# A change to a kernel

A Trainium2 kernel in raw Bass. Each change is traced through the code before it is run; then its result is given, and at the end why.

## The inputs

The reference program's inputs, by name, type and shape:

~~~text
x: float32 [4, 512, 512]
ctx_512: float32 [4, 512, 128]
L0_xattn_W0: float32 [8, 128, 64]
L0_xattn_a_self0: float32 [8, 64]
L0_xattn_a_neigh0: float32 [8, 64]
L0_xattn_b0: float32 [8, 64]
L0_xattn_W1: float32 [8, 512, 64]
L0_xattn_a_self1: float32 [8, 64]
L0_xattn_a_neigh1: float32 [8, 64]
L0_xattn_b1: float32 [8, 64]
L0_ffn_gate_w: float32 [64, 512]
L0_ffn_gate_up_proj: float32 [64, 512, 384]
L0_ffn_down_proj: float32 [64, 192, 512]
L0_ffn_shared_gate_w: float32 [384, 512]
L0_ffn_shared_up_w: float32 [384, 512]
L0_ffn_shared_down_w: float32 [512, 384]
~~~

## The kernel

This version passes the check below. Parts that the changes do not touch are left out, as marked.

~~~python
from contextlib import ExitStack
import concourse.bass as bass
import concourse.mybir as mybir
F32 = mybir.dt.float32
U32 = mybir.dt.uint32
I32 = mybir.dt.int32
F16 = mybir.dt.float16
ALU = mybir.AluOpType
ACT = mybir.ActivationFunctionType
AX_X = mybir.AxisListType.X
P = 128
B, N, D = 4, 512, 512
FIN, H, O = 128, 8, 64
T = B * N
NT = T // P
TB = N // P
KC = D // P
E, TOPK, CAP = 64, 6, 128
I = 192
IH = I // 2
SI = 2 * I
SC = SI // P
ROW = D + E
# ... lines 24 to 33 stand in the diff
EG = E // 8
ROUND = 12582912.0
FORCE_GENERAL = False
def due(value):
# ... lines 38 to 44 left out
def allocate(nc, ctx, k):
    def sb(name, shape, dt=F32):
        return ctx.enter_context(nc.sbuf_tensor(name, shape, dt))
    k.x = sb("x", [P, NT, D])
    k.ident = sb("ident", [P, P])
    k.ones = sb("ones", [P, P])
    k.flag = sb("flag", [1, 1], I32)
    k.gateT = sb("gateT", [P, KC, E])
    k.upT = sb("upT", [P, KC, 2 * SI])
    k.downT = sb("downT", [P, SC, D])
    k.mhalf = sb("mhalf", [P, NT])
# ... lines 56 to 61 left out
    k.pick_a = sb("pick_a", [P, (2 * SLO - 1) * SHI], F16)
    k.pick_z = sb("pick_z", [P, (2 * SLO - 1) * SHI], F16)
# ... lines 64 to 67 left out
def main_block(nc, k, a):
    with ExitStack() as ctx:
        def sb(name, shape, dt=F32):
            return ctx.enter_context(nc.sbuf_tensor(name, shape, dt))
        def sem(name):
            return ctx.enter_context(nc.semaphore(name))
# ... lines 74 to 86 left out
        sumsq = sb("sumsq", [P, NT])
        gap = sb("gap", [P, NT])
        rowstat = sb("rowstat", [P, 2])
        small = sb("small", [H, 5, O])
        bounds = sb("bounds", [H, 8])
# ... lines 92 to 98 left out
        table = sb("table", [P, E], U32)
        token_of = sb("token_of", [P, E])
        spare = sb("spare", [P, E])
        spare2 = sb("spare2", [P, E])
# ... lines 103 to 106 left out
        with ExitStack() as first:
# ... lines 108 to 123 left out
            cross = at("cross", [P, EG, SLO, 8], F16)
# ... lines 125 to 156 left out
        y = sb("y", [P, YB, D])
        shid = [shid0, shid1]
        nodes_in = [sem(f"nodes_in{b}") for b in range(B)]
        x_in = [sem(f"x_in{b}") for b in range(B)]
        w0_in, b0_in, small_in, w1_in, b1_in, raw_in = (sem(s) for s in ("w0_in", "b0_in", "small_in", "w1_in", "b1_in", "raw_in"))
        consts, vch, pch = sem("consts"), sem("vch"), sem("pch")
        node_ready, top_ready, ix_ready = (sem(s) for s in ("node_ready", "top_ready", "ix_ready"))
        node2_in = [sem(f"node2_in{j}") for j in range(2)]
        node_stored = [sem(f"node_stored{b}") for b in range(B)]
        feat_out = [sem(f"feat_out{t}") for t in range(TB)]
        picked_in = [sem(f"picked_in{t}") for t in range(TB)]
        turn_done, turn_sb = sem("turn_done"), sem("turn_sb")
        l1_done, l1_exp, h1_ready = (sem(s) for s in ("l1_done", "l1_exp", "h1_ready"))
        l2_done, s2_ready, l2_exp, z2_ready, x2_ready = (sem(s) for s in ("l2_done", "s2_ready", "l2_exp", "z2_ready", "x2_ready"))
        absw_done, colsum_done, colsum_read = (sem(s) for s in ("absw_done", "colsum_done", "colsum_read"))
        abs_small, abs_nodes, squared, sq_ready, sq_rstd = (
            sem(s) for s in ("abs_small", "abs_nodes", "squared", "sq_ready", "sq_rstd"))
        stats_ready, stats_done = sem("stats_ready"), sem("stats_done")
        var_ready, rstd_ready, xn_ready = (sem(s) for s in ("var_ready", "rstd_ready", "xn_ready"))
        rows_out = [sem(f"rows_out{j}") for j in range(2)]
        wts_out = [sem(f"wts_out{j}") for j in range(2)]
        logits, below_ready, exp_done, rsum_ready, wts_full = (
            sem(s) for s in ("logits", "below_ready", "exp_done", "rsum_ready", "wts_full"))
        sel_ready, seen_ready, pos_done, lo_ready, onehot_ready, tbl_done = (
            sem(s) for s in ("sel_ready", "seen_ready", "pos_done", "lo_ready", "onehot_ready", "tbl_done"))
        resthot_ready, resttbl_done, cross2_ready, spare_done = (
            sem(s) for s in ("resthot_ready", "resttbl_done", "cross2_ready", "spare_done"))
        cross_ready, fin_done, table_ready = (sem(s) for s in ("cross_ready", "fin_done", "table_ready"))
        sup_done, sg_ready, shid_ready, sdn_done, x3_ready = (
            sem(s) for s in ("sup_done", "sg_ready", "shid_ready", "sdn_done", "x3_ready"))
        w_in = [sem(f"ew_in{u}") for u in range(U)]
        g_in = [sem(f"eg_in{u}") for u in range(GX)]
# ... lines 189 to 202 stand in the diff
        GT, GU, HT, DN = bank[5:7], (bank[0], bank[7]), bank[3], bank[4]
        wt = []
        for c in range(KC):
            wt.append(([gate_raw[:, :].rearrange("e (p c) -> e c p", c=KC)[:, c, :]], E, k.gateT[:, c, :]))
        for c in range(KC):
            for g in range(2):
                wt.append(([raw[:, g * SC + s, :].rearrange("q (p c) -> q c p", c=KC)[:, c, :] for s in range(SC)],
                           P, k.upT[:, c, g * SI:(g + 1) * SI]))
        for s in range(SC):
# ... lines 212 to 218 stand in the diff
                order.append(("nodes", n // TB + 2))
            order += [("wt", j) for j in wt_of(n)]
# ... lines 221 to 234 stand in the diff
        def earlier(e):
            return sum(lane(d) == lane(e) for d in range(e))
        in_lane = [sum(lane(e) == j for e in range(E)) for j in range(2)]
# ... lines 238 to 245 stand in the diff
        with nc.Block() as block:
            @block.sync
            def _(sp):
# ... lines 249 to 262 left out
                def clear(n):
                    if n == 0:
                        sp.wait_ge(zeroed, 1)
                    sp.dma_start(sums[n % 2][n // 2 * 2 * P:(n // 2 + 1) * 2 * P, :].rearrange("(p t) d -> p t d", t=2),
                                 shid0[:, 0:2, :]).then_inc(sums_clear, 16)
# ... lines 268 to 273 left out
                def load_expert(e):
                    u = e % U
# ... lines 276 to 281 left out
                sp.dma_start(w0[:].rearrange("f (h o) -> f h o", h=H),
# ... lines 283 to 309 left out
                for e in range(U):
                    load_expert(e)
                for e in range(U, E):
                    sp.wait_ge(dn_done, e - U + 1)
                    load_expert(e)
# ... lines 315 to 320 stand in the diff
                sp.wait_ge(y_ready, E)
                for b in range(B):
                    load_sum(0, b)
                for b in range(B):
                    store_out(b)
                sp.wait_ge(out_stored, 16 * B)
            @block.gpsimd
            def _(pool):
# ... lines 329 to 333 left out
                count(nc.gpsimd.memset(k.ident[:], 0.0))
                nc.gpsimd.affine_select(out=k.ident[:], in_=k.ident[:], compare_op=ALU.not_equal, fill=1.0,
                                        base=0, pattern=[[-1, P]], channel_multiplier=1)
                nc.gpsimd.memset(k.ones[:], 1.0)
                nc.gpsimd.memset(k.mhalf[:], -0.5).then_inc(consts, 1)
                nc.gpsimd.memset(shid0[:], 0.0).then_inc(zeroed, 1)
                nc.gpsimd.iota(digit_i[:], pattern=[[1, SHI]], base=0, channel_multiplier=0)
                nc.gpsimd.iota(token_i[:], pattern=[[N, B], [1, TB]], base=1, channel_multiplier=TB)
                nc.gpsimd.memset(k.tri[:], 1.0 / SLO)
                nc.gpsimd.memset(k.eighth[:], 1.0 / SLO)
                nc.gpsimd.memset(k.strict[:], 1.0 / SLO)
                nc.gpsimd.memset(k.upto[:], 1.0 / SLO)
                nc.gpsimd.memset(k.pick_a[:], 0.0)
                count(nc.gpsimd.memset(k.pick_z[:], 0.0))
                mid = slice((SLO - 1) * SHI, SLO * SHI)
# ... lines 349 to 368 left out
                pool.sem_inc(consts, 1)
# ... lines 370 to 375 left out
                def pick(b):
                    pool.wait_ge(node2_in[b % 2], 16 * TB * (b // 2 + 1))
                    for t in range(TB):
                        pool.wait_ge(feat_out[t], 16 * (b + 1))
                    if b:
                        pool.wait_ge(x2_ready, b * TB)
                    for t in range(TB):
                        pool.indirect_dma_start(
                            picked[:, t, :], None, a[f"feat_dram{b}"],
                            bass.IndirectOffsetOnAxis(ap=node2[:, b * TB + t:b * TB + t + 1], axis=0)).then_inc(picked_in[t], 16)
                def scale(b):
                    here = slice(b * TB, (b + 1) * TB)
                    pool.wait_ge(var_ready, b + 1)
                    if b >= 2:
                        pool.wait_ge(xn_ready, (b - 1) * TB)
                    count(nc.gpsimd.tensor_tensor(k.rstd[:, here], k.rstd[:, here], k.mhalf[:, here], ALU.pow))
                    nc.gpsimd.tensor_tensor(shift[:, b % 2, :], negmean[:], k.rstd[:, here], ALU.mult).then_inc(rstd_ready, 1)
# ... lines 393 to 402 left out
                def weigh(b):
                    pool.wait_ge(sel_ready, b + 1)
                    pool.wait_ge(exp_done, b + 1)
                    count(nc.gpsimd.tensor_tensor(ex[:], ex[:], sel[:, b * TB:(b + 1) * TB, :], ALU.mult))
# ... lines 407 to 409 left out
                    nc.gpsimd.tensor_tensor(wts[:, b % 2], ex[:],
                                            rsum[:].rearrange("p (t u) -> p t u", u=1).broadcast_to([P, TB, E]),
                                            ALU.mult).then_inc(wts_full, 1)
                    pool.wait_ge(wts_full, b + 1)
                    pool.dma_start(a["rows_dram"][b * N:(b + 1) * N, D:ROW].rearrange("(p t) r -> p t r", t=TB),
                                   wts[:, b % 2]).then_inc(wts_out[b % 2], 16)
                node_of_node(0)
# ... lines 417 to 438 stand in the diff
                    if earlier(e):
                        pool.wait_ge(added[lane(e)], 16 * earlier(e))
                    pool.indirect_dma_start(sums[lane(e)], bass.IndirectOffsetOnAxis(ap=table[:, e:e + 1], axis=0),
                                            y[:, e % YB, :], None, compute_op=ALU.add).then_inc(added[lane(e)], 16)
                def gather(e):
                    if e >= GX:
                        pool.wait_ge(y_ready, e - GX + 1)
                    pool.indirect_dma_start(gx[:, e % GX, :], None, a["rows_dram"][:, :],
                                            bass.IndirectOffsetOnAxis(ap=table[:, e:e + 1], axis=0)).then_inc(g_in[e % GX], 16)
                for j in range(2):
                    pool.wait_ge(rows_out[j], 32)
                    pool.wait_ge(wts_out[j], 32)
# ... lines 451 to 461 stand in the diff
            def _(pe):
                def begin_turn(what):
                    if turn[what] >= 2:
                        pe.wait_ge(turn_sb, turn[what] - 1)
                    return XT[turn[what] % 2]
                def nodes_turn(b):
                    pe.wait_ge(nodes_in[b], 16)
                    to = begin_turn(("nodes", b))
                    for t in range(TB):
                        last = nc.tensor.transpose(to[:, t * P:(t + 1) * P], nodes[:, b * TB + t, :], k.ident[:])
                    last.then_inc(turn_done, 1)
                def weight_turn(j):
# ... lines 474 to 477 left out
                    for q, src in enumerate(parts):
                        last = nc.tensor.transpose(to[:, q * r:(q + 1) * r], src, k.ident[0:r, 0:r])
                    last.then_inc(turn_done, 1)
                def xn_turn(n):
                    pe.wait_ge(xn_ready, n + 1)
                    to = begin_turn(("xn", n))
                    for c in range(KC):
                        last = nc.tensor.transpose(to[:, c * P:(c + 1) * P], rows[:, (n // TB) % 2, n % TB, c * P:(c + 1) * P],
                                                   k.ident[:])
                    last.then_inc(turn_done, 1)
# ... lines 488 to 507 left out
                def gate(b):
                    pe.wait_ge(turn_sb, turn[("xn", b * TB + TB - 1)] + 1)
# ... lines 510 to 514 left out
                def turn_logits(b):
                    pe.wait_ge(turn_sb, turn[("lg", b)] + 1)
                    if b >= 2:
                        pe.wait_ge(lo_ready, b - 1)
                    elif b:
                        pe.wait_ge(s2_ready, NT)
                    else:
                        pe.wait_ge(colsum_read, 1)
                    for t in range(TB):
                        last = nc.tensor.transpose(RANKS[b][:, t * E:(t + 1) * E], lgT[:, t * P:(t + 1) * P], k.ident[0:E, 0:E])
                    last.then_inc(logits, 1)
                def place(b):
                    pe.wait_ge(sel_ready, b + 1)
                    if b:
                        pe.wait_ge(seen_ready, b)
                    else:
                        nc.tensor.matmul(POS[:, RPOS], k.tri[:], rest[:], start=True, stop=True)
                    mine = sel[:, b * TB:(b + 1) * TB, :]
                    last = nc.tensor.matmul(RANKS[b], k.tri[:], mine.rearrange("p t e -> p (t e)"), start=True, stop=False)
                    if b:
                        last = nc.tensor.matmul(RANKS[b], k.eighth[:],
                                                seen[:, b:b + 1, :].broadcast_to([P, TB, E]), start=False, stop=False)
                    for t in range(TB - 1):
                        nc.tensor.matmul(RANKS[b][:, (t + 1) * E:TB * E], k.upto[:],
                                         mine[:, t:t + 1, :].broadcast_to([P, TB - 1 - t, E]), start=False, stop=False)
                    for t in range(1, TB):
                        last = nc.tensor.matmul(RANKS[b][:, 0:t * E], k.strict[:],
                                                mine[:, t:t + 1, :].broadcast_to([P, t, E]), start=False, stop=(t == TB - 1))
                    last.then_inc(pos_done, 1)
                def invert(b):
                    pe.wait_ge(onehot_ready, b + 1)
                    if b == 0:
                        pe.wait_ge(colsum_read, 2)
                    for t in range(TB):
                        for g in range(EG):
                            last = nc.tensor.matmul(TBL[:, g * 64:(g + 1) * 64], ones_hi[:, t, g].rearrange("p a e -> p (a e)"),
                                                    ones_lo[:, t, :, g * 8:(g + 1) * 8],
                                                    start=(b == 0 and t == 0 and g == 0), stop=(b == B - 1 and t == TB - 1),
                                                    skip_group_check=True)
                    last.then_inc(tbl_done, 1)
# ... lines 555 to 566 left out
                def half_up(b, s, g):
                    m = b * SC + s
                    if s == 0 and b:
                        pe.wait_ge(x3_ready, b * TB)
# ... lines 571 to 578 left out
                def shared_down(b, t):
                    n = b * TB + t
                    if t >= 2:
                        pe.wait_ge(x3_ready, n - 1)
                    else:
                        pe.wait_ge(shid_ready, b * SC + SC)
                    for s in range(SC):
                        last = nc.tensor.matmul(UP[t % 2][:], shid[b % 2][:, s, t * P:(t + 1) * P], k.downT[:, s, :],
                                                start=(s == 0), stop=(s == SC - 1))
                    last.then_inc(sdn_done, 1)
                def unit(u):
                    b, r = u // units, u % units
                    if r < 2 * SC:
                        half_up(b, r // 2, r % 2)
                    else:
                        shared_down(b, r - 2 * SC)
# ... lines 595 to 600 left out
                for n in range(NT):
                    b, t = n // TB, n % TB
                    if b + 1 < B:
                        first_layer(b + 1, t)
                    if t == TB - 1 and b + 2 < B:
# ... lines 606 to 615 left out
                        last.then_inc(colsum_done, 1)
                    for m in xn_of.get(n, ()):
                        xn_turn(m)
                    if n == 13:
# ... lines 620 to 661 stand in the diff
                        pe.wait_ge(gxT_ready, e - 1)
                    for c in range(KC):
                        last = nc.tensor.transpose(GT[e % 2][:, c * P:(c + 1) * P], gx[:, e % GX, c * P:(c + 1) * P], k.ident[:])
                    last.then_inc(gT_done, 1)
                def down(e):
                    pe.wait_ge(hidT_ready, e + 1)
                    if e:
                        pe.wait_ge(y_ready, e)
                    for j in range(2):
                        last = nc.tensor.matmul(DN[:], hidT[:, e % 2, j, :], dn_w[:, e % U, j, :],
                                                start=(j == 0), stop=(j == 1))
                    last.then_inc(dn_done, 1)
                pe.wait_ge(table_ready, 1)
                transposes(0)
                for e in range(E):
                    pe.wait_ge(w_in[e % U], 64 * (e // U + 1))
# ... lines 678 to 680 left out
                    for c in range(KC):
                        last = nc.tensor.matmul(GU[e % 2][:, 0:2 * I], gxT[:, e % 2, c, :], gu_w[:, e % U, c, :],
                                                start=(c == 0), stop=(c == KC - 1))
                    last.then_inc(gu_done, 1)
# ... lines 685 to 691 stand in the diff
                    pe.wait_ge(hid_ready, e + 1)
                    for j in range(2):
# ... lines 694 to 699 stand in the diff
                    act.wait_ge(turn_done, turn[what] + 1)
                    nc.scalar.activation(dst, src_of(XT[turn[what] % 2]), ACT.Copy).then_inc(turn_sb, 1)
                def copy_nodes(b):
# ... lines 703 to 708 left out
                def copy_xn(n):
                    if n == 0:
                        act.wait_ge(colsum_done, 1)
                    evict(("xn", n), xnT[:, :, n * P:(n + 1) * P], lambda src: src[:].rearrange("p (c q) -> p c q", c=KC))
                def copy_logits(b):
# ... lines 714 to 717 left out
                    evict(("lg", b), lgT[:], lambda src: src[0:E, :])
# ... lines 719 to 737 left out
                def squares(n):
# ... lines 739 to 741 left out
                    nc.scalar.activation(square[:, n % 2, :], k.x[:, n, :], ACT.Square, accum_out=sumsq[:, n:n + 1]).then_inc(squared, 1)
                def norm(n):
                    b, t = n // TB, n % TB
                    if t == 0:
                        act.wait_ge(rstd_ready, b + 1)
                        if b >= 2:
                            act.wait_ge(rows_out[b % 2], 16)
                    nc.scalar.activation(rows[:, b % 2, t, :].rearrange("q (c p) -> q p c", c=KC),
                                         k.x[:, n, :].rearrange("q (p c) -> q p c", c=KC), ACT.Identity,
                                         scale=k.rstd[:, n:n + 1], bias=shift[:, b % 2, t:t + 1]).then_inc(xn_ready, 1)
# ... lines 752 to 769 left out
                act.dma_start(b1bc[:], a["b1"].rearrange("h o -> (h o)").rearrange("(u d) -> u d", u=1)
                              .broadcast_to([P, H * O])).then_inc(b1_in, 16)
# ... lines 772 to 776 left out
                for n in range(NT + 1):
                    b, t = n // TB, n % TB
                    if b + 1 < B:
# ... lines 780 to 782 left out
                    for m in xn_of.get(n - 1, ()):
                        copy_xn(m)
                    if n - 1 == 13:
                        copy_logits(0)
                    if t == TB - 1 and b + 2 < B:
# ... lines 788 to 797 left out
                    if n == 9:
                        norm(0)
                    if n == 10:
                        norm(1)
                        norm(2)
                    if n == 11:
                        norm(3)
                    if n == 12:
# ... lines 806 to 814 stand in the diff
                for t in range(TB):
                    norm(2 * TB + t)
                for t in range(TB):
                    copy_xn(2 * TB + t)
# ... lines 819 to 822 left out
                for t in range(TB):
                    norm(3 * TB + t)
                for t in range(TB):
                    copy_xn(3 * TB + t)
# ... lines 827 to 832 left out
                for j in range(4):
                    nc.scalar.activation(small[:, j, :], small[:, j, :], ACT.Abs,
                                         accum_out=bounds[:, 3 + j:4 + j]).then_inc(abs_small, 1)
# ... lines 836 to 838 left out
                def unit(u):
                    b, r = u // units, u % units
                    if r < 2 * SC and r % 2 == 0:
                        silu(b, r // 2)
# ... lines 843 to 849 left out
                for e in range(E):
                    act.wait_ge(gu_done, e + 1)
                    if e:
                        act.wait_ge(hid_ready, e)
                    nc.scalar.activation(eg[:], GU[e % 2][:, 0:I], ACT.Silu).then_inc(eg_ready, 1)
# ... lines 855 to 861 stand in the diff
                def link(ins):
                    chain[0] += 1
                    ins.then_inc(vch, 1)
                    dve.wait_ge(vch, chain[0])
# ... lines 866 to 913 left out
                def sum_of_exp(b):
                    dve.wait_ge(exp_done, b + 1)
                    if b:
                        dve.wait_ge(wts_full, b)
                    nc.vector.reciprocal(rsum[:], esum[:]).then_inc(rsum_ready, 1)
                def choose(b):
                    lg = RANKS[b].rearrange("p (t e) -> p t e", t=TB)
# ... lines 921 to 935 left out
                    if b == 0:
                        link(nc.vector.tensor_scalar(mine, krep[:, :, 0:E], -500.0, None, ALU.is_lt))
                        nc.vector.tensor_scalar(rest[:], sel[:, 0, :], -1.0, 1.0, ALU.mult, ALU.add).then_inc(sel_ready, 1)
                        dve.wait_ge(sel_ready, 1)
                        nc.vector.tensor_scalar(resttok[:], rest[:], k.token[:, 0:1], None, ALU.mult)
                    else:
                        nc.vector.tensor_scalar(mine, krep[:, :, 0:E], -500.0, None, ALU.is_lt).then_inc(sel_ready, 1)
# ... lines 943 to 948 left out
                def split_high(b):
# ... lines 950 to 952 left out
                    if b == 0:
                        link(nc.vector.tensor_scalar(rhi[:], POS[:, RPOS], ROUND, -ROUND, ALU.add, ALU.add))
                        nc.vector.scalar_tensor_tensor(rlo[:], rhi[:], -1.0, POS[:, RPOS], ALU.mult, ALU.add)
                    link(nc.vector.tensor_scalar(hi[:].rearrange("p t e -> p (t e)"), RANKS[b], ROUND, -ROUND, ALU.add, ALU.add))
                    nc.vector.scalar_tensor_tensor(lo[:].rearrange("p t e -> p (t e)"), hi[:].rearrange("p t e -> p (t e)"), -1.0,
                                                   RANKS[b], ALU.mult, ALU.add).then_inc(lo_ready, 1)
                    if b:
                        dve.wait_ge(tbl_done, b)
                    for i in range(SHI):
                        nc.vector.tensor_scalar(ones_hi[:, :, :, i, :], hi[:].rearrange("p t (g e) -> p t g e", e=8),
                                                float(i), None, ALU.is_equal)
                def split_low(b):
                    dve.wait_ge(lo_ready, b + 1)
                    for j in range(SLO):
                        last = nc.vector.scalar_tensor_tensor(ones_lo[:, :, j, :], lo[:], j / SLO + 1.0 / (2 * SLO) - 0.5, seltok[:, b % 2],
                                                              ALU.is_equal, ALU.mult)
                    last.then_inc(onehot_ready, 1)
                def split_rest():
                    for j in range(SLO):
                        nc.vector.scalar_tensor_tensor(rest_lo[:, j, :], rlo[:], j / SLO + 1.0 / (2 * SLO) - 0.5, resttok[:],
                                                       ALU.is_equal, ALU.mult)
                    nc.vector.tensor_tensor(rest_hi[:], rhi[:].rearrange("p (g u e) -> p g u e", u=1, e=8).broadcast_to([P, EG, SHI, 8]),
                                            k.digit[:].rearrange("p (v a u) -> p v a u", v=1, u=1).broadcast_to([P, EG, SHI, 8]),
                                            ALU.is_equal).then_inc(resthot_ready, 1)
                def cross_of(dst, src, ready):
                    nc.vector.tensor_tensor(dst[:].rearrange("p g l e -> p (g l) e"), src[:].rearrange("p (x e) -> p x e", e=8),
                                            k.same_e[:].rearrange("p (u e) -> p u e", u=1).broadcast_to([P, 64, 8]),
                                            ALU.mult).then_inc(ready, 1)
                def shared_up(b, s):
                    m = b * SC + s
                    dve.wait_ge(sup_done, 2 * m + 2)
                    dve.wait_ge(sg_ready, m + 1)
                    if s == 0 and b >= 2:
                        dve.wait_ge(sdn_done, (b - 1) * TB)
                    if m == 0:
                        dve.wait_ge(sums_clear, 16 * NT)
# ... lines 989 to 994 stand in the diff
                for t in range(ahead[0]):
                    largest(t)
                for n in range(NT):
# ... lines 998 to 1000 left out
                    if b + 1 < B:
# ... lines 1002 to 1004 left out
                    if n == 2 * TB - 2:
                        dve.wait_ge(consts, 2)
                        nc.vector.memset(key[:], 1.0)
                        nc.vector.tensor_reduce(k.same_e[:], k.ident[:].rearrange("p (a e) -> p e a", e=8), AX_X, ALU.add)
                    if n == 10:
                        dve.wait_ge(colsum_done, 1)
                        for j in range(2):
                            nc.vector.tensor_reduce(f[:, j:j + 1], CS[j][0:1, :], AX_X, ALU.max).then_inc(colsum_read, 1)
                    if n == 14:
                        dve.wait_ge(abs_nodes, 1)
                        nc.vector.tensor_reduce(rowstat[:, 0:1], nodes[:].rearrange("p t f -> p (t f)"),
                                                AX_X, ALU.max).then_inc(abs_nodes, 1)
# ... lines 1017 to 1022 left out
                elu2(NT - 2)
                add(2, (0, 1))
                elu2(NT - 1)
                add(2, (2, 3))
# ... lines 1027 to 1048 stand in the diff
                nc.vector.tensor_tensor(bounds[:, 0:1], bounds[:, 3:4], bounds[:, 4:5], ALU.add)
# ... lines 1050 to 1087 stand in the diff
                        dve.wait_ge(added[lane(e - YB)], 16 * (earlier(e - YB) + 1))
                    nc.vector.tensor_scalar(y[:, e % YB, :], DN[:], gx[:, e % GX, D + e:D + e + 1], None,
                                            ALU.mult).then_inc(y_ready, 1)
                def unit(u):
                    b, r = u // units, u % units
                    if r >= 2 * SC:
                        shared_down(b * TB + r - 2 * SC)
                    elif r % 2:
                        shared_up(b, r // 2)
                for e in range(E):
# ... lines 1098 to 1100 left out
                    nc.vector.tensor_tensor(hid[:].rearrange("s j p -> s p j"), GU[e % 2][:, I:2 * I].rearrange("s (p j) -> s p j", j=2),
                                            eg[:].rearrange("s (p j) -> s p j", j=2), ALU.mult).then_inc(hid_ready, 1)
                    if e:
                        scaled(e - 1)
# ... lines 1105 to 1123 stand in the diff
            return ctx.enter_context(nc.sbuf_tensor(name, shape, dt))
        loaded = ctx.enter_context(nc.semaphore("g_loaded"))
        nodes_in = ctx.enter_context(nc.semaphore("g_nodes_in"))
        g_passed = ctx.enter_context(nc.semaphore("g_passed"))
        xg = sb("g_x", [P, TB, D])
# ... lines 1129 to 1132 left out
        mhalf = sb("g_mhalf", [P, TB])
        mask = sb("g_mask", [P, TB, N])
        inT = sb("g_inT", [P, KC, N])
        feat = sb("g_feat", [P, TB, H * O])
        work = sb("g_work", [P, TB, N])
        attn = sb("g_attn", [P, 2, TB, H])
# ... lines 1139 to 1143 left out
        o = sb("g_o", [P, TB, H * O])
        w0 = sb("g_w0", [P, 1, H * O])
        w1 = sb("g_w1", [P, KC, H * O])
        avec = sb("g_avec", [P, 6, H * O])
        bank = k.psum
# ... lines 1149 to 1162 left out
        def load_weights(sp):
            sp.dma_start(w0[:, 0, :].rearrange("f (h o) -> f h o", h=H), a["W0"].rearrange("h f o -> f h o")).then_inc(loaded, 16)
# ... lines 1165 to 1167 left out
            for j, name in enumerate(("a_self0", "a_neigh0", "b0", "a_self1", "a_neigh1", "b1")):
                sp.dma_start(avec[:, j, :], a[name].rearrange("h o -> (h o)").rearrange("(u d) -> u d", u=1)
                             .broadcast_to([P, H * O])).then_inc(loaded, 16)
            sp.wait_ge(loaded, 16 * (1 + KC + 6))
        for engine in (nc.vector, nc.scalar, nc.tensor, nc.gpsimd, nc.sync):
            engine.sem_inc(g_passed, 1)
# ... lines 1174 to 1219 left out
        with nc.Fori(0, B) as b:
            def load(sp):
# ... lines 1222 to 1224 left out
                sp.sem_inc(g_passed, 1)
# ... lines 1226 to 1249 left out
def general_experts(nc, k, a):
    with ExitStack() as ctx:
# ... lines 1252 to 1257 left out
        xn = sb("ge_xn", [P, KC, P])
# ... lines 1259 to 1279 left out
        bank = k.psum
# ... lines 1281 to 1298 left out
        for engine in (nc.vector, nc.scalar, nc.tensor, nc.gpsimd, nc.sync):
            engine.sem_inc(g_passed, 1)
# ... lines 1301 to 1339 left out
        with nc.Fori(0, E) as e:
            def load(sp):
# ... lines 1342 to 1344 left out
                sp.sem_inc(g_passed, 1)
# ... lines 1346 to 1359 left out
        def store(sp):
# ... lines 1361 to 1363 left out
            sp.wait_ge(stored, 16 * B)
        stage(sync=store)
def build(nc, a):
    k = Kernel()
    with ExitStack() as ctx:
        allocate(nc, ctx, k)
        main_block(nc, k, a)
        flag = nc.values_load(k.flag[0:1, 0:1], min_val=0, max_val=1)
# ... lines 1372 to 1400 left out
~~~

## The check

Each version is built for the chip and then run in the instruction-level simulator with its race detector on. The run must end, and the outputs must be finite and agree with the reference within bounds. A version can fail by a data race, a semaphore race, a deadlock, NaN or inf, wrong values, a read of memory that it has not written, or a refusal by the build. The simulator fills memory that was never written with NaN and refuses most reads of bytes that still belong to an earlier tile.

## Change 1, to the kernel above

~~~diff
--- before.py
+++ after.py
@@ -24,10 +24,12 @@
 EPS = 1e-5
 LRELU = 0.2
 MASK_VAL = -1e10
-U = 5
+U = 6
 GX = 6
 YB = 8
-LAST = 4
+LAST = 2
+EARLY = 5
+LATE = 8
 EXP_FLOOR = -87.336
 SLO = 8
 SHI = CAP // SLO
@@ -189,14 +191,14 @@
         gT_done, gxT_ready, gu_done, eg_ready, hid_ready, hT_done, hidT_ready, dn_done, y_ready = (
             sem(s) for s in ("egT_done", "gxT_ready", "gu_done", "eg_ready", "hid_ready",
                              "hT_done", "hidT_ready", "dn_done", "y_ready"))
-        zeroed, sums_clear = sem("zeroed"), sem("sums_clear")
+        zeroed, sums_clear, all_sent = sem("zeroed"), sem("sums_clear"), sem("all_sent")
         added = [sem(f"added{j}") for j in range(2)]
         sum_in = [[sem(f"sum{j}_in{b}") for b in range(B)] for j in range(2)]
         merged, total_ready, out_stored = (sem(s) for s in ("merged", "total_ready", "out_stored"))
         bank = k.psum
         L1, L2, XT = bank[1:3], bank[3:5], bank[5:7]
         LGS, RPOS, RFIN, LIST = (slice(0, 256), slice(256, 512)), slice(256, 320), slice(320, 384), slice(384, 448)
-        POS, TBL, RTB, ST = bank[0], bank[7], bank[3], bank[4]
+        POS, TBL, RTB, ST = bank[0], bank[7], bank[3], bank[1]
         RANKS = [(bank[0], bank[4])[b % 2][:, LGS[b % 2]] for b in range(B)]
         CS = (bank[0], bank[7])
         UP = bank[1:3]
@@ -212,7 +214,7 @@
             wt.append(([raw_down[:, c, s * P:(s + 1) * P] for c in range(KC)], P, k.downT[:, s, :]))
         def wt_of(n):
             return range(2 * (n - 2), min(2 * (n - 2) + 2, len(wt))) if 2 <= n < 2 + (len(wt) + 1) // 2 else ()
-        xn_of = {10: (0,), 11: (1, 2), 12: (3,), 14: (4, 5), 15: (6, 7)}
+        xn_of = {10: (0,), 11: (1, 2), 12: (3,), 15: (4, 5)}
         order = [("nodes", 0), ("nodes", 1)]
         for n in range(NT):
             if n % TB == TB - 1 and n // TB + 2 < B:
@@ -221,14 +223,13 @@
             order += [("xn", m) for m in xn_of.get(n, ())]
             if n == 13:
                 order.append(("lg", 0))
-        order.append(("lg", 1))
+        order += [("xn", 6), ("xn", 7), ("lg", 1)]
         order += [("xn", m) for m in range(2 * TB, 3 * TB)] + [("lg", 2)]
         order += [("xn", m) for m in range(3 * TB, 4 * TB)] + [("lg", 3)]
         turn = {what: at_ for at_, what in enumerate(order)}
         units = 10
-        spread = E - LAST
         def first_unit(e):
-            return min(e * units * (B - 1) // spread, units * (B - 1))
+            return EARLY + min(e * (units * B - EARLY - LATE) // (E - 2), units * B - EARLY - LATE)
         sums = [a["out"], nc.dram_tensor("odd_sum", (T, D), F32, kind="Internal").ap()]
         def lane(e):
             return e % 2 if e < E - LAST else 0
@@ -238,8 +239,7 @@
         gu_flat = gu_w[:].rearrange("p u c n -> p (u c n)")
         def part_of(j, b):
             if j == 0:
-                return (gu_flat[:, b * TB * D:(b + 1) * TB * D].rearrange("p (t d) -> p t d", t=TB) if b < B - 1
-                        else y[:, TB:2 * TB, :])
+                return gu_flat[:, b * TB * D:(b + 1) * TB * D].rearrange("p (t d) -> p t d", t=TB)
             return xnT[:, :, b * N:(b + 1) * N] if b < B - 1 else y[:, 0:TB, :]
         node_after = {7: 2, 11: 3}
         ahead = [2, 3, 5, 7, 8, 9, 10, 11, 12, 12, 13, 14, 15, 15, 16] + [NT] * 3
@@ -315,6 +315,7 @@
                 sp.wait_ge(added[1], 16 * in_lane[1])
                 sp.wait_ge(added[0], 16 * (earlier(E - LAST)))
                 sp.wait_ge(x3_ready, NT - TB)
+                sp.wait_ge(y_ready, E - YB + TB)
                 for b in range(B):
                     load_sum(1, b)
                 sp.wait_ge(added[0], 16 * in_lane[0])
@@ -417,22 +418,20 @@
                 node_of_node(1)
                 pick(0)
                 scale(0)
+                pick(1)
                 node_of_node(2)
-                pick(1)
                 scale(1)
                 pick(2)
                 node_of_node(3)
                 count_seen(0)
+                scale(2)
                 pick(3)
-                scale(2)
                 weigh(0)
                 count_seen(1)
                 scale(3)
                 weigh(1)
                 count_seen(2)
                 weigh(2)
-                pool.wait_ge(sq_ready, 1)
-                nc.gpsimd.tensor_tensor(sumsq[:], sumsq[:], k.mhalf[:], ALU.pow).then_inc(sq_rstd, 1)
                 weigh(3)
                 def scatter(e):
                     pool.wait_ge(y_ready, e + 1)
@@ -451,11 +450,14 @@
                 pool.wait_ge(table_ready, 1)
                 for e in range(GX):
                     gather(e)
+                pool.wait_ge(sq_ready, 1)
+                nc.gpsimd.tensor_tensor(sumsq[:], sumsq[:], k.mhalf[:], ALU.pow).then_inc(sq_rstd, 1)
                 pool.wait_ge(sums_clear, 16 * NT)
                 for e in range(E):
                     scatter(e)
                     if e + GX < E:
                         gather(e + GX)
+                pool.sem_inc(all_sent, 1)
                 for j in range(2):
                     pool.wait_ge(added[j], 16 * in_lane[j])
             @block.tensor
@@ -620,42 +622,45 @@
                         gate(0)
                     if n == 14:
                         turn_logits(0)
+                xn_turn(6)
+                xn_turn(7)
+                place(0)
                 gate(1)
-                place(0)
                 turn_logits(1)
                 unit(0)
                 for t in range(TB):
                     xn_turn(2 * TB + t)
                 place(1)
-                invert(0)
                 gate(2)
                 turn_logits(2)
+                invert(0)
                 unit(1)
                 for t in range(TB):
                     xn_turn(3 * TB + t)
                 gate(3)
+                turn_logits(3)
                 place(2)
                 invert(1)
                 invert_rest()
-                turn_logits(3)
                 unit(2)
                 place(3)
-                invert(2)
-                unit(3)
                 pe.wait_ge(cross2_ready, 1)
                 collect(RFIN, cross2, k.pick_z, lambda lo_: lo_).then_inc(spare_done, 1)
+                unit(3)
+                invert(2)
                 invert(3)
                 pe.wait_ge(cross_ready, 1)
                 collect(LIST, cross, k.pick_a, lambda lo_: SLO - 1 - lo_).then_inc(fin_done, 1)
-                pe.wait_ge(stats_ready, 1)
-                for j in range(2):
-                    nc.tensor.matmul(ST[0:1, j * P:(j + 1) * P], rowstat[:, j:j + 1], k.ident[:], start=True, stop=True)
-                for j in range(3):
-                    last = nc.tensor.matmul(ST[0:1, 2 * P + j * H:2 * P + (j + 1) * H], bounds[:, j:j + 1], k.ident[0:H, 0:H],
-                                            start=True, stop=True)
-                last.then_inc(stats_done, 1)
-                for u in range(4, units):
+                for u in range(4, EARLY):
                     unit(u)
+                def statistics():
+                    pe.wait_ge(stats_ready, 1)
+                    for j in range(2):
+                        nc.tensor.matmul(ST[0:1, j * P:(j + 1) * P], rowstat[:, j:j + 1], k.ident[:], start=True, stop=True)
+                    for j in range(3):
+                        last = nc.tensor.matmul(ST[0:1, 2 * P + j * H:2 * P + (j + 1) * H], bounds[:, j:j + 1], k.ident[0:H, 0:H],
+                                                start=True, stop=True)
+                    last.then_inc(stats_done, 1)
                 def transposes(e):
                     pe.wait_ge(g_in[e % GX], 16 * (e // GX + 1))
                     if e >= 2:
@@ -685,7 +690,9 @@
                     if e + 1 < E:
                         transposes(e + 1)
                     for u in range(first_unit(e), first_unit(e + 1)):
-                        unit(units + u)
+                        unit(u)
+                    if e == 2:
+                        statistics()
                     if e:
                         down(e - 1)
                         pe.wait_ge(hidT_ready, e)
@@ -694,6 +701,8 @@
                         last = nc.tensor.transpose(HT[0:IH, j * P:(j + 1) * P], hid[:, j, :], k.ident[:])
                     last.then_inc(hT_done, 1)
                 down(E - 1)
+                for u in range(units * B - LATE, units * B):
+                    unit(u)
             @block.scalar
             def _(act):
                 def evict(what, dst, src_of):
@@ -806,9 +815,11 @@
                         nc.scalar.activation(nodes[:], nodes[:], ACT.Abs).then_inc(abs_nodes, 1)
                     if n == 13:
                         store_rows(0)
-                    if n in (13, 14):
-                        norm(2 * n - 22)
-                        norm(2 * n - 21)
+                    if n in (14, 15):
+                        norm(2 * n - 24)
+                        norm(2 * n - 23)
+                copy_xn(6)
+                copy_xn(7)
                 copy_logits(1)
                 store_rows(1)
                 gate_exp(0)
@@ -855,7 +866,9 @@
                     if e + 1 < E:
                         gx_copy(e + 1)
                     for u in range(first_unit(e), first_unit(e + 1)):
-                        unit(units + u)
+                        unit(u)
+                for u in range(units * B - LATE, units * B):
+                    unit(u)
             @block.vector
             def _(dve):
                 chain = [0]
@@ -989,6 +1002,8 @@
                     nc.vector.tensor_tensor(shid[b % 2][:, s, :], UP[1][:], sg[:, m % 2, :], ALU.mult).then_inc(shid_ready, 1)
                 def shared_down(t):
                     dve.wait_ge(sdn_done, t + 1)
+                    if t >= NT - TB:
+                        dve.wait_ge(merged, t + 1)
                     nc.vector.tensor_tensor(k.x[:, t, :], UP[t % 2][:], k.x[:, t, :], ALU.add).then_inc(x3_ready, 1)
                 for c in range(KC):
                     first_layer(0, c)
@@ -1027,22 +1042,31 @@
                 scale_of(2)
                 split_high(0)
                 choose(1)
+                split_low(0)
                 add(3, range(TB))
                 scale_of(3)
-                split_low(0)
-                split_rest()
                 choose(2)
                 split_high(1)
                 split_low(1)
+                split_rest()
                 shared_up(0, 0)
                 choose(3)
                 split_high(2)
                 split_low(2)
+                sum_of_exp(3)
                 dve.wait_ge(resttbl_done, 1)
                 cross_of(cross2, RTB, cross2_ready)
                 split_high(3)
                 split_low(3)
-                sum_of_exp(3)
+                dve.wait_ge(spare_done, 1)
+                nc.vector.tensor_copy(spare[:], POS[:, RFIN])
+                shared_up(0, 1)
+                dve.wait_ge(tbl_done, B)
+                cross_of(cross, TBL, cross_ready)
+                dve.wait_ge(fin_done, 1)
+                link(nc.vector.scalar_tensor_tensor(spare2[:], POS[:, LIST], 0.0, spare[:], ALU.is_equal, ALU.mult))
+                link(nc.vector.scalar_tensor_tensor(token_of[:], spare2[:], -1.0, POS[:, LIST], ALU.add, ALU.add))
+                nc.vector.tensor_copy(table[:], token_of[:]).then_inc(table_ready, 1)
                 dve.wait_ge(squared, NT)
                 nc.vector.tensor_scalar(sumsq[:], sumsq[:], 1.0 / D, EPS, ALU.mult, ALU.add).then_inc(sq_ready, 1)
                 dve.wait_ge(abs_small, 5)
@@ -1050,38 +1074,28 @@
                 nc.vector.tensor_tensor(bounds[:, 1:2], bounds[:, 5:6], bounds[:, 6:7], ALU.add)
                 nc.vector.tensor_reduce(bounds[:, 2:3], small[:, 4, :], AX_X, ALU.max)
                 link(nc.vector.tensor_tensor(gap[:], top[:, :, 0], top[:, :, 1], ALU.subtract))
-                dve.wait_ge(spare_done, 1)
-                nc.vector.tensor_copy(spare[:], POS[:, RFIN])
-                dve.wait_ge(tbl_done, B)
-                cross_of(cross, TBL, cross_ready)
-                shared_up(0, 1)
-                dve.wait_ge(sq_rstd, 1)
-                link(nc.vector.tensor_tensor(gap[:], gap[:], sumsq[:], ALU.mult))
-                link(nc.vector.tensor_scalar(gap[:], gap[:], -0.99, 23.7 * 6e-7, ALU.mult, ALU.add))
-                nc.vector.tensor_reduce(rowstat[:, 1:2], gap[:], AX_X, ALU.max).then_inc(stats_ready, 1)
-                dve.wait_ge(fin_done, 1)
-                link(nc.vector.scalar_tensor_tensor(spare2[:], POS[:, LIST], 0.0, spare[:], ALU.is_equal, ALU.mult))
-                link(nc.vector.scalar_tensor_tensor(token_of[:], spare2[:], -1.0, POS[:, LIST], ALU.add, ALU.add))
-                nc.vector.tensor_copy(table[:], token_of[:]).then_inc(table_ready, 1)
-                shared_up(0, 2)
-                dve.wait_ge(stats_done, 1)
-                for j in range(2):
-                    nc.vector.tensor_reduce(f[:, 2 + j:3 + j], ST[0:1, j * P:(j + 1) * P], AX_X, ALU.max)
-                link(nc.vector.tensor_reduce(f[:, 4:7], ST[0:1, 2 * P:2 * P + 3 * H].rearrange("p (j h) -> p j h", h=H), AX_X, ALU.max))
-                link(nc.vector.tensor_scalar(f[:, 0:2], f[:, 0:2], 1.002 * SLO, 1e-4, ALU.mult, ALU.add))
-                for t in range(TB):
-                    shared_down(t)
-                link(nc.vector.tensor_tensor(f[:, 8:9], f[:, 2:3], f[:, 0:1], ALU.mult))
-                link(nc.vector.tensor_tensor(f[:, 9:10], f[:, 8:9], f[:, 6:7], ALU.add))
-                link(nc.vector.tensor_tensor(f[:, 9:10], f[:, 9:10], f[:, 1:2], ALU.mult))
-                link(nc.vector.tensor_tensor(f[:, 8:9], f[:, 8:9], f[:, 4:5], ALU.mult))
-                link(nc.vector.scalar_tensor_tensor(f[:, 9:10], f[:, 9:10], f[:, 5:6], f[:, 8:9], ALU.mult, ALU.add))
-                link(nc.vector.tensor_scalar(f[:, 9:10], f[:, 9:10], -2.1 / MASK_VAL, -120.0 / MASK_VAL, ALU.mult, ALU.add))
-                link(nc.vector.tensor_tensor(f[:, 10:11], f[:, 9:10], f[:, 3:4], ALU.add))
-                link(nc.vector.tensor_scalar(f[:, 11:12], f[:, 10:11], 0.0, -1.0, ALU.is_lt, ALU.mult))
-                link(nc.vector.tensor_scalar(k.flag[:], f[:, 11:12], 1.0, None, ALU.add))
-                if FORCE_GENERAL:
-                    link(nc.vector.memset(k.flag[:], 1))
+                def statistics():
+                    dve.wait_ge(sq_rstd, 1)
+                    link(nc.vector.tensor_tensor(gap[:], gap[:], sumsq[:], ALU.mult))
+                    link(nc.vector.tensor_scalar(gap[:], gap[:], -0.99, 23.7 * 6e-7, ALU.mult, ALU.add))
+                    nc.vector.tensor_reduce(rowstat[:, 1:2], gap[:], AX_X, ALU.max).then_inc(stats_ready, 1)
+                def judge():
+                    dve.wait_ge(stats_done, 1)
+                    for j in range(2):
+                        nc.vector.tensor_reduce(f[:, 2 + j:3 + j], ST[0:1, j * P:(j + 1) * P], AX_X, ALU.max)
+                    link(nc.vector.tensor_reduce(f[:, 4:7], ST[0:1, 2 * P:2 * P + 3 * H].rearrange("p (j h) -> p j h", h=H), AX_X, ALU.max))
+                    link(nc.vector.tensor_scalar(f[:, 0:2], f[:, 0:2], 1.002 * SLO, 1e-4, ALU.mult, ALU.add))
+                    link(nc.vector.tensor_tensor(f[:, 8:9], f[:, 2:3], f[:, 0:1], ALU.mult))
+                    link(nc.vector.tensor_tensor(f[:, 9:10], f[:, 8:9], f[:, 6:7], ALU.add))
+                    link(nc.vector.tensor_tensor(f[:, 9:10], f[:, 9:10], f[:, 1:2], ALU.mult))
+                    link(nc.vector.tensor_tensor(f[:, 8:9], f[:, 8:9], f[:, 4:5], ALU.mult))
+                    link(nc.vector.scalar_tensor_tensor(f[:, 9:10], f[:, 9:10], f[:, 5:6], f[:, 8:9], ALU.mult, ALU.add))
+                    link(nc.vector.tensor_scalar(f[:, 9:10], f[:, 9:10], -2.1 / MASK_VAL, -120.0 / MASK_VAL, ALU.mult, ALU.add))
+                    link(nc.vector.tensor_tensor(f[:, 10:11], f[:, 9:10], f[:, 3:4], ALU.add))
+                    link(nc.vector.tensor_scalar(f[:, 11:12], f[:, 10:11], 0.0, -1.0, ALU.is_lt, ALU.mult))
+                    link(nc.vector.tensor_scalar(k.flag[:], f[:, 11:12], 1.0, None, ALU.add))
+                    if FORCE_GENERAL:
+                        link(nc.vector.memset(k.flag[:], 1))
                 def scaled(e):
                     dve.wait_ge(dn_done, e + 1)
                     if e >= YB:
@@ -1105,19 +1119,37 @@
                     dve.wait_ge(hT_done, e + 1)
                     nc.vector.tensor_copy(hidT[:, e % 2, :, :].rearrange("p j q -> p (j q)"), HT[0:IH, 0:2 * P]).then_inc(hidT_ready, 1)
                     for u in range(first_unit(e), first_unit(e + 1)):
-                        unit(units + u)
+                        unit(u)
+                    if e == 1:
+                        statistics()
+                    if e == 3:
+                        judge()
                 scaled(E - 1)
                 def merge(j, b):
                     dve.wait_ge(sum_in[j][b], 16)
                     for n in range(b * TB, (b + 1) * TB):
-                        if j == 0:
+                        if j == 0 and b < B - 1:
                             dve.wait_ge(merged, n + 1)
+                        elif j == 0 or b < B - 1:
+                            dve.wait_ge(x3_ready, n + 1)
                         nc.vector.tensor_tensor(k.x[:, n, :], k.x[:, n, :], part_of(j, b)[:, n - b * TB, :],
                                                 ALU.add).then_inc((total_ready, merged)[j], 1)
-                dve.wait_ge(x3_ready, NT)
-                for j in (1, 0):
-                    for b in range(B):
-                        merge(j, b)
+                last = B - 1
+                dve.wait_ge(all_sent, 1)
+                merge(1, 0)
+                shared_up(last, 1)
+                merge(1, 1)
+                merge(1, 2)
+                merge(0, 0)
+                shared_up(last, 2)
+                merge(1, last)
+                merge(0, 1)
+                shared_down(last * TB)
+                shared_down(last * TB + 1)
+                merge(0, 2)
+                shared_down(last * TB + 2)
+                shared_down(last * TB + 3)
+                merge(0, last)
 def general_block(nc, k, a):
     with ExitStack() as ctx:
         def sb(name, shape, dt=F32):
~~~

### Trace

1. Hunks in order.
- Constants: U 5→6, LAST 4→2, EARLY=5, LATE=8. These touch `gu_w`/`dn_w` slots, `w_in` and `lane`.
- Semaphore `all_sent` is new. `ST` moves from bank[4] to bank[1], which is also `UP[0]`.
- `xn_of`, `order`: xn 6 and 7 move behind the loop.
- `first_unit` becomes absolute and spreads batches 0 to 3.
- `part_of(0,3)` moves from `y` to `gu_flat`.
- SP: one extra wait on `y_ready`.
- Pool: picks and scales reordered, `sq_rstd` pow placed after the first gathers, `all_sent` increment added.
- PE: place, invert and collect reordered; `statistics()` at e == 2; the last 8 units after `down(E-1)`.
- ACT: norms 4 to 7 later, `unit(u)`, tail units.
- DVE: table built earlier, `statistics()` at e == 1, `judge()` at e == 3, merges interleaved with tail units, `shared_down` waits on `merged`.

2. Space and slots. `gu_w` grows by 4·384·4 = 6144 bytes per partition and `dn_w` by 2·512·4 = 4096. The total cannot be formed because the allocations are left out. `w_in` counts by `e // U` and the loads wait on `dn_done, e - U + 1`, both in terms of U. This is consistent.

3. Transposition turns. PE runs xn_turn 6, 7, then `gate(1)`, `turn_logits(1)`. ACT runs `copy_xn(6)`, `copy_xn(7)`, `copy_logits(1)`. `order` has ("xn",6), ("xn",7), ("lg",1). The three agree. xn 4 and 5 sit at n = 15 in `xn_of`, and ACT issues norms 4, 5 at n = 14 and norms 6, 7 at n = 15, before they are needed.

4. Does the earlier `turn_logits(3)` overwrite live ranks? It writes `RANKS[3]`, bank 4 columns 256:512, where `RANKS[1]` stood. It waits `lo_ready, 2`, which `split_high(1)` gives after reading `RANKS[1]`. This closes.

5. Does the DVE/PE front form a cycle? `split_high(1)` needs `tbl_done` 1, from `invert(0)`, which follows `gate(2)` and `turn_logits(2)`. Those need norms 8 to 11, hence `rstd_ready` 3, from Pool's `scale(2)`. Pool needs `var_ready` 3 (`scale_of(2)`, already issued) and `sel_ready` 1 for `count_seen(0)`. No cycle. `split_high(3)` needs `tbl_done` 3; PE reaches `invert(2)` after `cross2_ready`, which DVE gives before `split_high(3)`. PE's `unit(3)` needs `UP[1]` free, and `shared_up(0,0)` is issued earlier. The collect into RFIN writes bank 0 only after `cross2_ready`, which follows `split_high(2)`'s read of bank 0. This closes too.

6. Pool's `sq_rstd` after `table_ready`: DVE increments `table_ready` before `sq_ready`, and waits on `sq_rstd` only at e == 1. PE waits on `stats_ready` at e == 2. DVE at e == 1 needs `hT_done` 2, given by PE at e = 1, before its statistics. No deadlock.

7. Which units run at which e? Total is 40, less 13 leaves 27, divided over 62. `first_unit`: e=0→5, 1→5, 2→5, 3→6 (81//62=1), 4→6 (108//62=1), 5→7 (135//62=2), 31→18, 62→32, 63→32. So e=2 runs unit 5, e=4 runs unit 6, and the tail runs 32 to 39. With SC = 3, unit 4 is `half_up(0,2,0)`, unit 5 is `half_up(0,2,1)` and unit 6 is `shared_down(0,0)`, which writes `UP[0]`.

8. Is `UP[0]` free when PE writes ST at e = 2? The last reader is `silu(0,2)` on ACT. Its pre-loop call is in left-out lines. Taking it to stand there, ACT issues it before the expert loop; `eg_ready` for e = 1 comes later on the strict FIFO of ACT, and DVE sends `stats_ready` after e = 1. The write is plausibly covered; the exact lines are not printed.

9. Is ST read before `UP[0]` is written again? The reader is `judge()` on DVE at e == 3: `tensor_reduce(f[:, 2 + j:3 + j], ST[0:1, j * P:(j + 1) * P], ...)` and the reduce over `ST[0:1, 2 * P:2 * P + 3 * H]`. The next writer is PE unit 6 at e = 4: `matmul(UP[t % 2][:], ...)` with t = 0, all 512 columns of bank 1. Its own wait is the else branch: `pe.wait_ge(shid_ready, b * SC + SC)`, value 3. `shared_up(0,2)` gives that value at DVE e = 2, before `judge()`.

10. Does another wait cover it? PE at the end of e = 3 waits `hid_ready, 4`, given before the DVE work behind `hT_done` 4, so before `judge()`. At e = 4, before the unit, PE waits `w_in[4]` (a first load), left-out lines 678-680, then `transposes(5)`: `g_in[5]` and `gxT_ready, e - 1` with its own e. `down(3)`, with `hidT_ready` 4, comes after the units, and that count is also given before `judge()`.

11. Could lines 678-680 hold a wait that orders it? After `judge()`, DVE's next printed expert increment is `hid_ready` 5. That needs the eg data of expert 4, which ACT makes after `gu_done, 5`, which PE gives only after those lines and the gate/up matmuls. `y_ready` 4 needs `dn_done` 4, from `down(3)`, after the unit. A wait there on either would deadlock. The routes through ACT carry at most `hid_ready` 4. The `vch` chain is awaited only by DVE in the printed lines. So nothing printed orders the read before the write, and the usual loop semaphores cannot.

12. What is the conflict? `judge()` reads partition 0 of bank 1 while `shared_down(0,0)` writes 128 partitions of it. The Trainium skill's PSUM page says that TensorE and VectorE on one bank and quadrant together raise a collision, and that PSUM must be semaphore-guarded by bank. `stats_done` orders only the statistics write before the read. The reverse direction is absent. In the old code ST was bank 4, and DVE read it before the expert loop, ahead of the `hidT_ready` 1 that `down(0)` waits for; the new home lacks such a guard.

13. The tail. `gu_flat` has 6·4·384 = 9216 elements and part_of(0,3) ends at 8192, inside. SP loads sum 0 after `y_ready, E`, so gate/up reads are finished. Slots y[0:4] were last used by experts 56 to 59; `y_ready` 60 and the `added` counts (31 for lane 1, 31 for lane 0) cover them, while 60 to 63 use slots 4 to 7. Good.

14. Tail order. `merge(1,3)` precedes `shared_down(12)`, which waits `merged, 13`. PE's `shared_down` n = 14 waits `x3_ready, 13`, given by DVE's first. `merge(0,3)` waits `x3_ready, n + 1`. Tail units 33 and 35 match `shared_up(3,1)` and `shared_up(3,2)`. `all_sent` follows Pool's last scatter, which needs `y_ready` 64, already issued. No cycle.

15. Weighing. The front reordering and the tail close on the printed waits. The space total and the pre-loop `silu` remain unseen. The first fault met is the unguarded reuse of bank 1: the `judge()` read against `unit(6)` at e = 4, a pair with no order on any schedule. The race detector should report it, a data race in PSUM.

Verdict before the run: it fails with a data race (chance of passing: 9 in 100).

### Result

The version failed with a data race.

~~~text
PsumBankConflict: PSUM bank conflict (core 0): DVE READ(bank1) and the earlier PE WRITE(bank1) both use PSUM bank 1, partitions 0-31, and nothing orders them: the earlier instruction is PE instruction #511 and engine DVE is only synchronized with PE instructions through #500.
Prior Instruction I-1980 :  PE Matmult out=[dt.float32@bank1_set:[[512, 128], [1, 512]]] in=[dt.float32@downT_set+1024:[[1536, 128], [1, 512]], dt.float32@shid0_set+1024:[[1536, 128], [1, 128]]] start_tensor_calc=False stop_tensor_calc=True tile_size=(128, 128) tile_position=(0, 0)  update:S[sdn_done]++1
Current Instruction I-4722 : DVE TensorReduce wait:S[stats_done]>=1 out=[dt.float32@f_set+2:[[16, 1], [1, 1]]] in=[dt.float32@bank1_set:[[512, 1], [1, 128]]] op=AluOpType.max axis=AxisListType.X 
Prior Instruction Traceback:
  File 
~~~

## Trying a fix

Steps 9 to 12 found it: PE #511 is `unit(6)`, last matmul into bank 1, and DVE's I-4722 is `judge()`'s first reduce. PE needs an order after that read; `judge()` at e == 2 precedes `hid_ready` 4, which PE already awaits at e = 3.

~~~diff
--- before.py
+++ after.py
@@ -1123,5 +1123,5 @@
                     if e == 1:
                         statistics()
-                    if e == 3:
+                    if e == 2:
                         judge()
                 scaled(E - 1)
~~~

At e = 2 `stats_done` is sent before `hT_done` 3, which DVE has already awaited, so no cycle arises. PE runs no unit at e = 3 and waits `hid_ready` 4 before `unit(6)`, so the reads come first. No space or count changes. The remaining risk is a second fault later in the experts or the tail that this stop hid, as parts of their waits are left out. Chance of passing: 84 in 100.

The patched version passed the check.

The run confirms that the moved `judge()` leaves no reported conflict and that the tail ends; it was not run on a chip. The patch cures the fault, since the reads of `ST` precede `hid_ready` 4. It gives up one expert's distance: the whole flag chain of `judge()`, not just those reads, now stands before that increment. The front reordering and the tail ran only together, so no single hunk is proven.

## Why change 1 failed

A PSUM bank that another engine still has to read may be rewritten only by a writer whose waits, directly or through other engines, cover that last read; the `stats_done` wait orders the other direction. The kernel's own code sets this need, and the PSUM page sets it by bank × quadrant. Before the change `ST` was `bank[4]`, and the next writer there, `down(0)`, waited for `hidT_ready` 1, which DVE issued after its reads.

On a chip the result would be at risk: by the code the read can take `shared_down` values into the flag, or by the PSUM page's bank × quadrant rule collide. The rule is that page's and the message's.

The trace in hindsight. The forecast was right. Step 9 decided it, with steps 10 and 11 ruling out other orders. Step 11 judged the left-out lines 678-680 by argument; the message agrees with it, since nothing orders the two. Step 12 speaks of a read during the write; the run had the write first, so the statistics were already overwritten. Step 8 rests on the unprinted pre-loop `silu` call; the patched version keeps `ST` in `bank[1]` and still passes, so no conflict was reported there. The space total left open in step 2 is settled for the build, as the program ran. Step 5's `sel_ready` need of `count_seen(0)` also rests on left-out lines. The orders that steps 13 and 14 argued for the tail held in the patched version's run.

To carry over. When a PSUM scratch result is moved to another bank and its reader is moved later in a software-pipelined loop, find the next writer of that bank by working out the unit schedule, and require a wait in front of that writer that is satisfied only after the reader has completed.
